# A change to a kernel

A Trainium2 kernel in raw Bass. Each change is traced through the code before it is run; then its result is given, and at the end why.

## The inputs

From the reference program:

~~~python
kernel_name = 'mk_lm_tower_d1_tok_ids256_r4_776507'
~~~

The reference program's inputs, by name, type and shape:

~~~text
x: int32 [8, 2048]
L0_tok_ple_table: float32 [32000, 512]
L0_attn_Wq_comp: float32 [64, 64]
L0_attn_Wkv_comp: float32 [64, 64]
L0_attn_Wqc: float32 [64, 48]
L0_attn_Wqr: float32 [64, 16]
L0_attn_Wkc: float32 [64, 48]
L0_attn_Wkr: float32 [64, 16]
L0_attn_Wv: float32 [64, 64]
L0_ffn_route_id: int32 [64]
L0_ffn_Wi: float32 [128, 64]
L0_ffn_bi: float32 [128]
L0_ffn_Wr: float32 [2, 16, 128, 128]
L0_ffn_br: float32 [2, 16, 128]
L0_ffn_Ws: float32 [2, 1, 128, 128]
L0_ffn_bs: float32 [2, 1, 128]
L0_ffn_Wo: float32 [64, 128]
L0_ffn_bo: float32 [64]
~~~

## The kernel

This version passes the check below. Parts that the changes do not touch are left out, as marked.

~~~python
from contextlib import ExitStack
import concourse.bass as bass
import numpy as np
from concourse import mybir
from concourse.alu_op_type import AluOpType as ALU
ACT = mybir.ActivationFunctionType
AX = mybir.AxisListType
F32 = mybir.dt.float32
F32R = mybir.dt.float32r
BF16 = mybir.dt.bfloat16
I32 = mybir.dt.int32
P = 128
D = 64
BATCH, SEQ = 8, 2048
VOCAB, HIDDEN = 32000, 512
SLICE = 3
ROPE = 16
HID, N_LAYERS, N_EXPERTS = 128, 2, 16
ROUTED = BATCH * SEQ // 64
EPS = 1e-5
TILES = SEQ // P
QB = 512
BLOCKS = SEQ // QB
TPB = QB // P
EW = N_LAYERS * HID + N_LAYERS
WOW = 96
NEG = -1e30
def attention_chunks():
    chunks = []
    for i in range(BLOCKS):
        for kt in range(0, TPB * i, 2):
            chunks.append((i, [(kt, 0, QB, 0, ""), (kt + 1, 0, QB, QB, "")]))
        k = TPB * i
        chunks.append((i, [(k, 0, 512, 0, "edge"), (k + 1, 128, 384, 512, "edge")]))
        chunks.append((i, [(k + 2, 256, 256, 0, "edge"), (k + 3, 256, 256, 256, "full+edge")]))
    return chunks
CHUNKS = attention_chunks()
NS = len(CHUNKS)
LAST = [max(n for n, ch in enumerate(CHUNKS) if ch[0] == i) for i in range(BLOCKS)]
PBUF = 3
DVE_ALONE = (5, 6)
LAG = 2
def max_pieces():
    return [(t, g) for t in range(TILES) for g in range(t // TPB + 1)]
PIECES = max_pieces()
NM = len(PIECES)
T_EVENTS = sorted(
# ... lines 48 to 51 left out
    + [(s, 1, "mT", c) for c, s in enumerate((12, 16, NS + 2, NS + 10))]
)
NT = len(T_EVENTS)
T_ORDER = [(k, c) for _, _, _, k, c in sorted((s % NS, pt, s >= NS, k, c) for s, pt, k, c in T_EVENTS)]
T_TAIL = [(k, c) for s, _, k, c in T_EVENTS if s >= NS]
MAX_AT = {10: 2, 11: 2, 13: 2, 14: 3, 15: 3}
MAX_AT.update({s: 2 for s in range(16, NS + 10)})
F_EVENTS = sorted(
    [(h // 2, h % 2, "attn", i) for i, h in enumerate((8, 16, 2, 4))]
    + [(min(h + 2 * j, 2 * NS - 1) // 2, min(h + 2 * j, 2 * NS - 1) % 2, k, c) for c, h in enumerate((19, 22, 29, 32))
       for j, k in enumerate(("x2T", "in", "mlp0", "mlp1", "out"))])
NF = len(F_EVENTS)
NF0 = 2
F_ORD = {(k, c): n for n, (_, _, k, c) in enumerate(F_EVENTS)}
F_ORD0 = {("attn", i): i for i in range(NF0)}
def tower_kernel(nc, ids, table, consts, rope, small, wi, wo, wr, ws, brt, bst, bi, bo, route, out):
    table_rows = table.rearrange("v (s d) -> (v s) d", d=D)
    out_v = out.rearrange("b (t p) d -> b p t d", p=P)
    with ExitStack() as ctx:
        def sb(name, shape, dt=F32):
            return ctx.enter_context(nc.sbuf_tensor(name, shape, dt))
        def bank(name, n=1):
            return ctx.enter_context(nc.psum_tensor(name, [P, 512 * n], F32))
        def sem(name):
            return ctx.enter_context(nc.semaphore(name))
        ident = sb("ident", [P, P])[:, :]
        conb = sb("conb", [P, 4 * P], BF16)
        identb, full_edge, edge, edge_q = conb[:, 0:P], conb[:, P:3 * P], conb[:, 2 * P:3 * P], conb[:, 3 * P:4 * P]
# ... lines 80 to 83 left out
        wi_h = sb("wi_h", [P, HID], F32R)
        wi_l = sb("wi_l", [P, HID], F32R)
        wo_sb = sb("wo_sb", [P, WOW])
        experts = sb("experts", [P, N_EXPERTS + 1, EW])
        bi_sb = sb("bi_sb", [P, 1])
# ... lines 89 to 96 left out
        G = [sb(f"G{n}", [P, TILES, D]) for n in range(2)]
# ... lines 98 to 100 left out
        XT = sb("XT", [P, QB])
        QK = sb("QK", [P, TPB, P])
        rt = sb("rt", [P, 2, TPB, 2, ROPE])
        QKs = sb("QKs", [P, TPB, 4 * D], F32R)
        QT = sb("QT", [P, QB], F32R)
        K1 = [sb(f"K1{n}", [P, SEQ], F32R) for n in range(2)]
        K2 = [sb(f"K2{n}", [P, SEQ], F32R) for n in range(2)]
        Q1 = [sb(f"Q1{n}", [P, SEQ], F32R) for n in range(2)]
        Q2 = [sb(f"Q2{n}", [P, SEQ], F32R) for n in range(2)]
        pm = [sb(f"pm{n}", [P, TPB, BLOCKS]) for n in range(2)]
        nm = [sb(f"nm{n}", [P, TPB]) for n in range(2)]
        mrow = sb("mrow", [TPB, P], F32R)
        prob_h = [sb(f"prob_h{n}", [P, 1024], F32R) for n in range(PBUF)]
        prob_l = [sb(f"prob_l{n}", [P, 1024], F32R) for n in range(PBUF)]
        prob = [sb(f"prob{n}", [P, 1024]) for n in range(2)]
# ... lines 116 to 120 left out
        YS = sb("YS", [P, QB])
# ... lines 122 to 124 left out
        H1b = sb("H1b", [P, TILES, D])
        X2s = sb("X2s", [P, TILES, P], F32R)
        X2T = sb("X2T", [P, QB], F32R)
        hid = [sb(f"hid{n}", [P, QB]) for n in range(3)]
        wexp = [sb(f"wexp{n}", [P, 2, EW]) for n in range(2)]
        O = [sb(f"O{n}", [P, TPB, D]) for n in range(2)]
        S = [bank(f"S{n}", 2) for n in range(2)]
        Y = bank("Y")
        M = bank("M")
        T = bank("T")
        F = bank("F")
# ... lines 136 to 142 left out
        hres_in = sem("hres_in")
# ... lines 144 to 155 left out
        mrow_in = sem("mrow_in")
# ... lines 157 to 162 left out
        m_full, m_free = sem("m_full"), sem("m_free")
        t_full, t_free = sem("t_full"), sem("t_free")
        f_full, f_free = sem("f_full"), sem("f_free")
        h1_done = sem("h1_done")
        h1b_ready = sem("h1b_ready")
        w_in = [sem(f"w_in{n}") for n in range(2)]
        out_dma = [sem(f"out_dma{n}") for n in range(2)]
        def due(n):
            return not isinstance(n, int) or n > 0
        def t_at(k, c, b):
            tail = (k, c) in T_TAIL
            if isinstance(b, int) and b == 0 and not tail:
                return [o for o in T_ORDER if o not in T_TAIL].index((k, c))
            n = T_ORDER.index((k, c))
            if isinstance(b, int) and b == BATCH - 1 and tail:
                n = T_TAIL.index((k, c))
            return NT * (b + tail) - len(T_TAIL) + n
        def f_at(k, c, it):
            if isinstance(it, int) and it == 0:
                return F_ORD0[k, c]
            n = F_ORD[k, c]
            if isinstance(it, int) and it == BATCH and k != "attn":
                n -= sum(1 for i in range(NF0) if F_ORD["attn", i] < n)
            return NF * it + (NF0 - NF) + n
        def piece_at(step, tail):
            s = step + NS * tail
            if s not in MAX_AT:
                return []
            first = sum(n for x, n in MAX_AT.items() if x < s)
            return list(range(first, first + MAX_AT[s]))
        def lagging(b, par, s, lag):
            return (b, par, s - lag) if s >= lag else (b - 1, 1 - par, s - lag + NS)
        def exists(b):
            return not isinstance(b, int) or 0 <= b < BATCH
        def cut(s):
            _, parts = CHUNKS[s]
            width = parts[-1][3] + parts[-1][2]
            return width, width if s in DVE_ALONE else width * 5 // 8
        def by_pool(b, s):
            return (NS - len(DVE_ALONE)) * b + sum(1 for m in range(s + 1) if m not in DVE_ALONE)
        def iteration(step_of, b, par):
            for s in range(NS):
                step_of(b, par, s)
        def run(eng, prologue, step_of):
            prologue()
            for b in (-2, -1, 0):
                iteration(step_of, b, b % 2)
            with eng.Fori(0, 3) as j:
                iteration(step_of, j * 2 + 1, 1)
                iteration(step_of, j * 2 + 2, 0)
            for b in (7, 8):
                iteration(step_of, b, b % 2)
        def on(b):
            if not isinstance(b, int):
                return True, True, True, True
            return 0 <= b < BATCH, 0 < b <= BATCH, -1 <= b < BATCH - 1, b < BATCH - 2
        block = ctx.enter_context(nc.Block())
        @block.sync
        def _(sp):
# ... lines 222 to 237 left out
            def step(b, par, s):
                attends, before, prepares, _ = on(b)
                if s == 0 and isinstance(b, int) and b == 0:
                    sp.wait_ge(ready, 4)
                if s == 13 and prepares:
                    if isinstance(b, int):
                        sp.wait_ge(gathered, 256 * (b + 2))
                    if due(b):
                        sp.wait_ge(h1b_ready, b)
                    sp.dma_start(H1[1 - par][:, :, :], G[1 - par][:, :, :]).then_inc(hres_in, 16)
                for (ev, _, k, c) in T_EVENTS:
                    if ev == s and prepares:
                        nb = b + 1
                        cols = slice(QB * c, QB * c + QB)
                        if k == "kT":
                            sp.wait_ge(t_free, t_at("kT", c, nb) + 1)
                            sp.dma_start(K2[1 - par][0:D, cols].bitcast(F32),
                                         K1[1 - par][0:D, cols].bitcast(F32)).then_inc(dup[c % 2], 16)
                        if k == "qT":
                            sp.wait_ge(t_free, t_at("qT", c, nb) + 1)
                            for dst, src in ((Q1[1 - par][0:D, cols], QT[D:P, :]), (Q1[1 - par][D:P, cols], QT[D:P, :]),
                                             (Q2[1 - par][0:D, cols], QT[0:D, :])):
                                sp.dma_start(dst.bitcast(F32), src.bitcast(F32)).then_inc(dup[c % 2], 16)
                    tail = ev - NS == s and attends
                    if (ev == s and prepares or tail) and k == "mT":
                        nb, q = (b, par) if tail else (b + 1, 1 - par)
                        sp.wait_ge(t_free, t_at("mT", c, nb) + 1)
                        sp.dma_start(Q2[q][D:D + 1, QB * c:QB * c + QB].bitcast(F32),
                                     mrow[:, :].bitcast(F32)).then_inc(mrow_in, 16)
                for (ev, _, k, c) in F_EVENTS:
                    if k == "x2T" and s == ev - 2 and before:
                        if c >= 2:
                            sp.wait_ge(f_free, f_at("mlp1", c - 2, b) + 1)
                        for r in range(2):
                            e = sp.value_load(route_e[0:1, bass.ds(8 * (b - 1) + 2 * c + r, 1)],
                                              min_val=0, max_val=N_EXPERTS)
                            sp.dma_start(wexp[c % 2][:, r, :], experts[:, bass.ds(e, 1), :].rearrange(
                                "p a n -> p (a n)")).then_inc(w_in[c % 2], 16)
                    if k == "out" and s == ev and before:
                        sp.wait_ge(f_free, f_at("out", c, b) + 1)
                        sp.dma_start(out_v[bass.ds(b - 1, 1), :, TPB * c:TPB * c + TPB, :].rearrange(
                            "a p t d -> (a p) t d"), O[c % 2][:, :, :]).then_inc(out_dma[c % 2], 16)
            run(sp, prologue, step)
            for n in range(2):
                sp.wait_ge(out_dma[n], 16 * (2 * BATCH + 1))
        @block.gpsimd
        def _(pool):
            def prologue():
                nc.gpsimd.memset(gate[:, :], 0.0)
                for n, x in enumerate((1.0 / D, EPS, -0.5)):
                    nc.gpsimd.memset(lnc[:, n:n + 1], x)
                nc.gpsimd.drain()
            def centre(n, src):
                p, st = nc.gpsimd, stat[n]
                p.tensor_tensor(st[:, 1, :], st[:, 0, :], lnc[:, 0:1].broadcast_to([P, TILES]), ALU.mult)
                p.drain()
                p.tensor_tensor(xn[n][:, :, :], src, st[:, 1, :].unsqueeze(2).broadcast_to([P, TILES, D]),
                                ALU.subtract).then_inc(ln_xc[n], 1)
            def normalise(n):
                p, st = nc.gpsimd, stat[n]
                for row, op in ((2, ALU.mult), (3, ALU.add), (4, ALU.pow)):
                    p.tensor_tensor(st[:, row + 1, :], st[:, row, :],
                                    lnc[:, row - 2:row - 1].broadcast_to([P, TILES]), op)
                    p.drain()
                p.tensor_tensor(xn[n][:, :, :], xn[n][:, :, :],
                                st[:, 5, :].unsqueeze(2).broadcast_to([P, TILES, D]), ALU.mult).then_inc(ln_x[n], 1)
            def step(b, par, s):
                attends, before, prepares, looks = on(b)
                lb, _, ls = lagging(b, par, s, 1)
                if exists(lb) and ls not in DVE_ALONE:
                    width, w = cut(ls)
                    pool.wait_ge(p_ready, NS * lb + ls + 1)
                    nc.gpsimd.tensor_tensor(prob_l[ls % PBUF][:, w:width], prob[ls % 2][:, w:width],
                                            prob_h[ls % PBUF][:, w:width].bitcast(F32),
                                            ALU.subtract).then_inc(pl_pool, 1)
                if s == 17 and looks:
                    pool.wait_ge(ln_sum[0], b + 3)
                    centre(0, G[par][:, :, :])
                if s == 19 and looks:
                    pool.wait_ge(ln_var[0], b + 3)
                    normalise(0)
                for (ev, _, k, c) in T_EVENTS:
                    if k == "proj" and ev == s and prepares:
                        nb = b + 1
                        pool.wait_ge(t_free, t_at("proj", c, nb) + 1)
                        r = QK[:, :, :].rearrange("p t (a d) -> p t a d", a=2)[:, :, :, D - ROPE:D]
                        cos, sin = (rope_sb[:, n, TPB * c:TPB * c + TPB] for n in range(2))
                        for half in range(2):
                            nc.gpsimd.tensor_tensor(rt[:, 1, :, :, half::2], r[:, :, :, 1 - half::2],
                                                    sin[:, :, :, half::2], ALU.mult)
                        nc.gpsimd.tensor_tensor(rt[:, 0], r, cos, ALU.mult).then_inc(turned, 1)
                        pool.wait_ge(turned, 4 * nb + c + 1)
                        nc.gpsimd.tensor_tensor(r, rt[:, 0], rt[:, 1], ALU.add).then_inc(roped, 1)
                if s == 2 and before:
                    pool.wait_ge(ln_sum[1], b)
                    centre(1, H1[1 - par][:, :, :])
                if s == 5 and before:
                    pool.wait_ge(ln_var[1], b)
                    normalise(1)
                if s == 1 and looks:
                    pool.wait_ge(rows_ready, b + 3)
                    if due(16 * (b + 1)):
                        pool.wait_ge(hres_in, 16 * (b + 1))
                    nc.gpsimd.tensor_tensor(gate[:, :], gate[:, :], gate[:, :], ALU.mult)
                if 1 <= s <= TILES and looks:
                    nc.gpsimd.indirect_dma_start(
                        out=G[par][:, s - 1, :], out_offset=None, in_=table_rows,
                        in_offset=bass.IndirectOffsetOnAxis(ap=rows_now[:, s - 1:s], axis=0),
                    ).then_inc(gathered, 16)
                if s == 12 and before:
                    pool.wait_ge(h1_done, 4 * b)
                    if not isinstance(b, int) or b > 1:
                        pool.wait_ge(f_free, f_at("out", 3, b - 1) + 1)
                    nc.gpsimd.tensor_tensor(H1b[:, :, :], H1[1 - par][:, :, :],
                                            bo_sb[:, :].unsqueeze(1).broadcast_to([P, TILES, D]),
                                            ALU.add).then_inc(h1b_ready, 1)
            run(pool, prologue, step)
        @block.scalar
        def _(act):
            def prologue():
                pass
            def relu(dst, src, bias):
                return nc.scalar.activation(dst, src, ACT.Relu, bias=bias)
            def step(b, par, s):
# ... lines 362 to 373 left out
                for point in range(2):
                    if point == 1 and attends:
                        if due(n - 1):
                            act.wait_ge(pl_dve, n - 1)
                            act.wait_ge(pl_pool, by_pool(b, s - 2) if s >= 2 else by_pool(b - 1, s - 2 + NS))
                        nc.scalar.activation(prob[s % 2][:, 0:width], S[s % 2][:, 0:width],
                                             ACT.Exp).then_inc(p_ready, 1)
                    lb, _, ls = lagging(b, par, s, LAG)
                    if point == 1 and exists(lb) and ls in LAST:
                        act.wait_ge(p_used, NS * lb + ls + 1)
                        nc.scalar.activation(YS[:, :], Y[:, :], ACT.Copy).then_inc(y_free, 1)
                    for (ev, pt, k, c) in T_EVENTS:
                        tail = ev - NS == s and attends
                        if pt != point or not (ev == s and prepares or tail):
                            continue
                        nb, q = (b, par) if tail else (b + 1, 1 - par)
                        act.wait_ge(t_full, t_at(k, c, nb) + 1)
                        cols = slice(QB * c, QB * c + QB)
                        if k == "xT":
# ... lines 393 to 397 left out
                        if k == "qT":
                            if due(64 * (2 * nb + (c + 1) // 2)):
                                act.wait_ge(dup[(c + 1) % 2], 64 * (2 * nb + (c + 1) // 2))
                            ins = nc.scalar.activation(QT[:, :], T[:, :], ACT.Copy)
                        if k == "mT":
                            if due(16 * (4 * nb + c)):
                                act.wait_ge(mrow_in, 16 * (4 * nb + c))
                            ins = nc.scalar.activation(mrow[:, :], T[0:TPB, 0:P], ACT.Copy, scale=-1.0)
                        ins.then_inc(t_free, 1)
                    for (ev, pt, k, c) in F_EVENTS:
                        if pt != point or ev != s or not before or k in ("attn", "out"):
                            continue
                        act.wait_ge(f_full, f_at(k, c, b) + 1)
                        if k == "x2T":
                            ins = nc.scalar.activation(X2T[:, :], F[:, :], ACT.Copy)
                        if k == "in":
                            ins = relu(hid[0][:, :], F[:, :], bi_sb[:, 0:1])
                        if k in ("mlp0", "mlp1"):
                            layer = int(k[3])
                            for r in range(2):
                                ins = relu(hid[layer + 1][:, ROUTED * r:ROUTED * r + ROUTED],
                                           F[:, ROUTED * r:ROUTED * r + ROUTED],
                                           wexp[c % 2][:, r, 2 * HID + layer:2 * HID + layer + 1])
                        ins.then_inc(f_free, 1)
                if s == 2 and prepares:
                    act.wait_ge(ln_x[0], b + 2)
                    if due(NS * b):
                        act.wait_ge(p_used, NS * b)
                    nc.scalar.activation(Xs[1 - par][:, :, 0:D], xn[0][:, :, :], ACT.Copy).then_inc(ln_h[0], 1)
                if s == 3 and before:
                    act.wait_ge(ln_xc[1], b)
# ... lines 429 to 440 left out
        def _(pe):
            def prologue():
                pe.wait_ge(load, 16 * 5)
                pe.wait_ge(ready, 2)
                nc.tensor.matmul(T[:, P:P + D], sm[:, 0:P], sm[:, 256:320], start=True, stop=True)
                nc.tensor.matmul(T[:, P + D:2 * P], sm[:, P:2 * P], sm[:, 320:384], start=True, stop=True)
                nc.tensor.matmul(T[:, 2 * P:2 * P + D], smc[:, :], sm[:, 384:448], start=True,
                                 stop=True).then_inc(folded, 1)
                pe.wait_ge(ready, 3)
            def scores(b, par, s):
                n = NS * b + s
                i, parts = CHUNKS[s]
                if due(n - 1):
                    pe.wait_ge(p_ready, n - 1)
                if s == 0:
                    for d in dup:
                        pe.wait_ge(d, 128 * (b + 1))
                    pe.wait_ge(mrow_in, 16 * (4 * b + 2))
                if s == LAST[1] + 1:
                    pe.wait_ge(mrow_in, 16 * (4 * b + 3))
                if s == LAST[2] + 1:
                    pe.wait_ge(mrow_in, 16 * (4 * b + 4))
                for kt, q0, w, col, mask in parts:
                    dst = S[s % 2][:, col:col + w]
                    qs = slice(QB * i + q0, QB * i + q0 + w)
                    ks = slice(P * kt, P * kt + P)
                    nc.tensor.matmul(dst, K1[par][:, ks], Q1[par][:, qs], start=True, stop=False)
                    ins = nc.tensor.matmul(dst, K2[par][:, ks], Q2[par][:, qs], start=False, stop=not mask)
                    if mask == "edge":
                        ins = nc.tensor.matmul(dst[:, 0:P], identb, edge, start=False, stop=True)
                    if mask == "full+edge":
                        ins = nc.tensor.matmul(dst, identb, full_edge, start=False, stop=True)
                ins.then_inc(s_full, 1)
            def values(b, par, s):
                i, parts = CHUNKS[s]
                first = s == 0 or CHUNKS[s - 1][0] != i
                pe.wait_ge(ph_ready, NS * b + s + 1)
                if s == 0:
                    pe.wait_ge(ones_in, b + 1)
                if first:
                    if due(4 * b + i):
                        pe.wait_ge(y_free, 4 * b + i)
                for low in range(2):
                    if low:
                        pe.wait_ge(pl_dve, NS * b + s + 1)
                        pe.wait_ge(pl_pool, by_pool(b, s))
                    for n, (kt, q0, w, col, _) in enumerate(parts):
                        last = s in LAST and n == len(parts) - 1 and low == 1
                        ins = nc.tensor.matmul(Y[:, q0:q0 + w], Xs[par][:, kt, :],
                                               (prob_l if low else prob_h)[s % PBUF][:, col:col + w],
                                               start=first and n == 0 and low == 0, stop=last)
                ins.then_inc(p_used, 1)
            def turn(k, c, nb, q):
                at = t_at(k, c, nb)
                if due(at):
                    pe.wait_ge(t_free, at)
                for j in range(TPB):
                    t = TPB * c + j
                    dst = T[:, P * j:P * j + P]
                    if k == "xT":
                        if j == 0 and c == 0:
                            pe.wait_ge(ln_l[0], nb + 1)
                        ins = nc.tensor.transpose(dst, Xs[q][:, t, :].bitcast(F32), ident)
                    if k == "proj":
                        if j == 0:
                            pe.wait_ge(t_free, t_at("xT", c, nb) + 1)
                        ins = nc.tensor.matmul(dst, XT[:, P * j:P * j + P], wqk[:, :], start=True, stop=True)
                    if k == "kT":
                        if j == 0:
                            pe.wait_ge(split, 4 * nb + c + 1)
                        ins = nc.tensor.transpose(dst, QKs[:, j, 2 * D:4 * D].bitcast(F32), ident)
                    if k == "qT":
                        ins = nc.tensor.transpose(dst, QKs[:, j, 0:2 * D].bitcast(F32), ident)
                if k == "mT":
                    pe.wait_ge(nm_ready, 4 * nb + c + 1)
                    ins = nc.tensor.transpose(T[0:TPB, 0:P], nm[c % 2][:, :], ident)
                ins.then_inc(t_full, 1)
            def piece(n, nb, q):
                t, g = PIECES[n]
                c = t // TPB
                if t % TPB == 0 and g == 0:
                    pe.wait_ge(dup[c % 2], 64 * (2 * nb + c // 2 + 1))
                if due(NM * nb + n):
                    pe.wait_ge(m_free, NM * nb + n)
                w = min(QB, P * (t + 1) - QB * g)
                last = g == c
                nc_w = max(w, 2 * P)
                ins = nc.tensor.matmul(M[:, 0:nc_w], Q1[q][:, P * t:P * t + P],
                                       K1[q][:, QB * g:QB * g + nc_w], start=True, stop=not last)
                if last:
                    ins = nc.tensor.matmul(M[:, w - P:w], identb, edge_q, start=False, stop=True)
                ins.then_inc(m_full, 1)
            def mlp(k, c, b):
                if due(f_at(k, c, b)):
                    pe.wait_ge(f_free, f_at(k, c, b))
                if k == "attn":
                    pe.wait_ge(y_free, 4 * b + c + 1 if c < NF0 else 4 * b + c - 3)
                    for j in range(TPB):
                        ins = nc.tensor.matmul(F[:, P * j:P * j + P], YS[:, P * j:P * j + P], wv[:, :],
                                               start=True, stop=True)
                if k == "x2T":
                    if c == 0:
                        pe.wait_ge(ln_l[1], b)
                    for j in range(TPB):
                        ins = nc.tensor.transpose(F[:, P * j:P * j + P], X2s[:, TPB * c + j, :].bitcast(F32), ident)
                if k == "in":
                    pe.wait_ge(f_free, f_at("x2T", c, b) + 1)
                    nc.tensor.matmul(F[:, :], wi_h[:, :], X2T[:, :], start=True, stop=False)
                    ins = nc.tensor.matmul(F[:, :], wi_l[:, :], X2T[:, :], start=False, stop=True)
                if k in ("mlp0", "mlp1"):
                    layer = int(k[3])
                    pe.wait_ge(f_free, f_at("in" if layer == 0 else "mlp0", c, b) + 1)
                    if layer == 0:
                        pe.wait_ge(w_in[c % 2], 32 * (2 * (b - 1) + c // 2 + 1))
                    for r in range(2):
                        cols = slice(ROUTED * r, ROUTED * r + ROUTED)
                        ins = nc.tensor.matmul(F[:, cols], wexp[c % 2][:, r, HID * layer:HID * layer + HID],
                                               hid[layer][:, cols], start=True, stop=True)
                if k == "out":
                    pe.wait_ge(f_free, f_at("mlp1", c, b) + 1)
                    for j in range(TPB):
                        ins = nc.tensor.matmul(F[:, P * j:P * j + WOW], hid[2][:, P * j:P * j + P],
                                               wo_sb[:, :], start=True, stop=True)
                ins.then_inc(f_full, 1)
            def step(b, par, s):
                attends, before, prepares, _ = on(b)
                if s == 0 and isinstance(b, int) and b == 0:
                    pe.wait_ge(ready, 4)
                if attends:
                    scores(b, par, s)
                todo = [(n, b + 1, 1 - par) for n in piece_at(s, 0)] if prepares else []
                todo += [(n, b, par) for n in piece_at(s, 1)] if attends else []
                half = (len(todo) + 1) // 2
                for point in range(2):
                    if point == 1:
                        lb, lpar, ls = lagging(b, par, s, LAG)
                        if exists(lb):
                            values(lb, lpar, ls)
                    now = todo[half:] if point else todo[:half]
                    if now:
                        piece(*now.pop(0))
                    for (ev, pt, k, c) in T_EVENTS:
                        if pt == point and ev == s and prepares:
                            turn(k, c, b + 1, 1 - par)
                        if pt == point and ev - NS == s and attends:
                            turn(k, c, b, par)
                    if now:
                        piece(*now.pop(0))
                    for (ev, pt, k, c) in F_EVENTS:
                        if pt == point and ev == s and (attends if k == "attn" and c < NF0 else before):
                            mlp(k, c, b)
            run(pe, prologue, step)
        @block.vector
        def _(dve):
# ... lines 595 to 654 left out
            def sums(n, which, src):
                nc.vector.tensor_reduce(stat[n][:, 2 * which, :], src, AX.X, ALU.add).then_inc(
                    (ln_sum if which == 0 else ln_var)[n], 1)
            def low_part(n, xs):
                nc.vector.tensor_tensor(xs[:, :, D:P], xn[n][:, :, :], xs[:, :, 0:D].bitcast(F32),
                                        ALU.subtract).then_inc(ln_l[n], 1)
            def reduce_piece(n, nb):
                t, g = PIECES[n]
                c = t // TPB
                w = min(QB, P * (t + 1) - QB * g)
                dve.wait_ge(m_full, NM * nb + n + 1)
                nc.vector.tensor_reduce(pm[c % 2][:, t % TPB, g:g + 1], M[:, 0:w], AX.X, ALU.max).then_inc(m_free, 1)
                if t % TPB == TPB - 1 and g == c:
                    nc.vector.drain()
                    nc.vector.tensor_reduce(nm[c % 2][:, :], pm[c % 2][:, :, 0:c + 1], AX.X, ALU.max).then_inc(nm_ready, 1)
                    nc.vector.drain()
            def step(b, par, s):
# ... lines 672 to 675 left out
                if s == 0 and looks and not (isinstance(b, int) and b == -2):
                    if due(256 * (b + 2)):
                        dve.wait_ge(gathered, 256 * (b + 2))
                    v.tensor_copy(rows_now[:, :], rows_all[:, bass.ds(TILES * (b + 2), TILES)]).then_inc(rows_ready, 1)
                if s == 17 and looks:
                    dve.wait_ge(gathered, 256 * (b + 3))
                    sums(0, 0, G[par][:, :, :])
                if s == 19 and looks:
                    dve.wait_ge(ln_sq[0], b + 3)
                    sums(0, 1, xn[1][:, :, :])
                todo = [(n, b + 1) for n in piece_at(s, 0)] if prepares else []
                todo += [(n, b) for n in piece_at(s, 1)] if attends else []
                half = (len(todo) + 1) // 2
                for point in range(2):
                    for one in (todo[half:] if point else todo[:half]):
                        reduce_piece(*one)
                    lb, _, ls = lagging(b, par, s, 1)
                    if point == 0 and s == 3 and prepares:
                        dve.wait_ge(ln_h[0], b + 2)
                        low_part(0, Xs[1 - par])
                    if point == 0 and exists(lb):
                        _, w = cut(ls)
                        dve.wait_ge(p_ready, NS * lb + ls + 1)
                        v.tensor_tensor(prob_l[ls % PBUF][:, 0:w], prob[ls % 2][:, 0:w],
                                        prob_h[ls % PBUF][:, 0:w].bitcast(F32),
                                        ALU.subtract).then_inc(pl_dve, 1)
                    for (ev, pt, k, c) in T_EVENTS:
                        if point == 0 or not prepares:
                            continue
                        if k == "proj" and ev + 1 == s:
# ... lines 706 to 715 left out
                            dve.wait_ge(t_full, t_at("xT", 3, b + 1) + 1)
                            v.memset(Xs[1 - par][:, :, D - 1:D].bitcast(F32), 1.0)
                            v.memset(Xs[1 - par][:, :, P - 1:P].bitcast(F32), 0.0).then_inc(ones_in, 1)
                    for (ev, pt, k, c) in F_EVENTS:
                        if pt != point or ev != s:
                            continue
                        if k == "attn" and (attends if c < NF0 else before):
                            hb, q = (b, par) if c < NF0 else (b - 1, 1 - par)
                            tiles = slice(TPB * c, TPB * c + TPB)
                            dve.wait_ge(f_full, f_at(k, c, b) + 1)
                            dve.wait_ge(hres_in, 16 * (hb + 1))
                            f = F[:, :].rearrange("p (t n) -> p t n", n=P)
# ... lines 728 to 732 left out
                            v.tensor_tensor(H1[q][:, tiles, :], att[:, :, :], H1[q][:, tiles, :],
                                            ALU.add).then_inc(h1_done, 1)
                        if k == "out" and before:
                            dve.wait_ge(f_full, f_at(k, c, b) + 1)
                            dve.wait_ge(h1b_ready, b)
                            dve.wait_ge(out_dma[c % 2], 16 * (2 * (b - 1) + c // 2 + 1))
                            f = F[:, :].rearrange("p (t n) -> p t n", n=P)
                            v.tensor_tensor(O[c % 2][:, :, :], f[:, :, 0:D], H1b[:, TPB * c:TPB * c + TPB, :],
                                            ALU.add).then_inc(f_free, 1)
                if s == 8 and before:
                    dve.wait_ge(ln_h[1], b)
                    low_part(1, X2s)
# ... lines 745 to 751 left out
_DTYPES = {"float32": F32, "int32": I32}
# ... lines 753 to 757 left out
    half = ROPE // 2
# ... lines 759 to 766 left out
def kernel(**inputs):
# ... lines 768 to 794 left out
    for name, v in arrays.items():
        v = np.ascontiguousarray(v)
        feeds[f"in_{name}"] = v
        args.append(nc.dram_tensor(f"in_{name}", v.shape, _DTYPES[v.dtype.name], kind="ExternalInput").ap())
    args.append(nc.dram_tensor("out_0", (BATCH, SEQ, D), F32, kind="ExternalOutput").ap())
# ... lines 800 to 803 left out
~~~

## The check

Each version is built for the chip and then run in the instruction-level simulator with its race detector on. The run must end, and the outputs must be finite and agree with the reference within bounds. A version can fail by a data race, a semaphore race, a deadlock, NaN or inf, wrong values, a read of memory that it has not written, or a refusal by the build. The simulator fills memory that was never written with NaN and refuses most reads of bytes that still belong to an earlier tile.

## Change 1, to the kernel above

~~~diff
--- before.py
+++ after.py
@@ -52,15 +52,21 @@
     + [(s, 1, "mT", c) for c, s in enumerate((12, 16, NS + 2, NS + 10))]
 )
 NT = len(T_EVENTS)
+T_FIRST = sorted([e for e in T_EVENTS if e[2] != "mT"] + [(15, 1, "mT", 0), (18, 1, "mT", 1)])
 T_ORDER = [(k, c) for _, _, _, k, c in sorted((s % NS, pt, s >= NS, k, c) for s, pt, k, c in T_EVENTS)]
 T_TAIL = [(k, c) for s, _, k, c in T_EVENTS if s >= NS]
 MAX_AT = {10: 2, 11: 2, 13: 2, 14: 3, 15: 3}
 MAX_AT.update({s: 2 for s in range(16, NS + 10)})
+MAX_FIRST = {13: 2, 14: 2, 16: 4, 17: 4, 18: 4, 19: 4}
+assert sum(MAX_FIRST.values()) == sum(n for s, n in MAX_AT.items() if s < NS)
 F_EVENTS = sorted(
     [(h // 2, h % 2, "attn", i) for i, h in enumerate((8, 16, 2, 4))]
     + [(min(h + 2 * j, 2 * NS - 1) // 2, min(h + 2 * j, 2 * NS - 1) % 2, k, c) for c, h in enumerate((19, 22, 29, 32))
        for j, k in enumerate(("x2T", "in", "mlp0", "mlp1", "out"))])
 NF = len(F_EVENTS)
+USES = ("x2T", "in", "mlp0", "mlp1", "out")
+F_LAST = [(1, 0, "attn", 2), (2, 0, "attn", 3)] + [(9 + 2 * j, 0, k, c) for j, k in enumerate(USES)
+                                                  for c in range(BLOCKS)]
 NF0 = 2
 F_ORD = {(k, c): n for n, (_, _, k, c) in enumerate(F_EVENTS)}
 F_ORD0 = {("attn", i): i for i in range(NF0)}
@@ -125,7 +131,7 @@
         H1b = sb("H1b", [P, TILES, D])
         X2s = sb("X2s", [P, TILES, P], F32R)
         X2T = sb("X2T", [P, QB], F32R)
-        hid = [sb(f"hid{n}", [P, QB]) for n in range(3)]
+        hid = [sb(f"hid{n}", [P, QB]) for n in range(2)]
         wexp = [sb(f"wexp{n}", [P, 2, EW]) for n in range(2)]
         O = [sb(f"O{n}", [P, TPB, D]) for n in range(2)]
         S = [bank(f"S{n}", 2) for n in range(2)]
@@ -163,6 +169,7 @@
         m_full, m_free = sem("m_full"), sem("m_free")
         t_full, t_free = sem("t_full"), sem("t_free")
         f_full, f_free = sem("f_full"), sem("f_free")
+        o_free = sem("o_free")
         h1_done = sem("h1_done")
         h1b_ready = sem("h1b_ready")
         w_in = [sem(f"w_in{n}") for n in range(2)]
@@ -172,24 +179,42 @@
         def t_at(k, c, b):
             tail = (k, c) in T_TAIL
             if isinstance(b, int) and b == 0 and not tail:
-                return [o for o in T_ORDER if o not in T_TAIL].index((k, c))
+                return [(k_, c_) for _, _, k_, c_ in T_FIRST].index((k, c))
             n = T_ORDER.index((k, c))
             if isinstance(b, int) and b == BATCH - 1 and tail:
                 n = T_TAIL.index((k, c))
             return NT * (b + tail) - len(T_TAIL) + n
+        def t_events(it):
+            return T_FIRST if isinstance(it, int) and it == -1 else T_EVENTS
+        def is_last(it):
+            return isinstance(it, int) and it == BATCH
+        def f_events(it):
+            return F_LAST if is_last(it) else F_EVENTS
+        def mlp_buffers(c, it):
+            if not is_last(it):
+                return F[:, :], X2T[:, :], hid[c % 2][:, :], wexp[c % 2][:, :, :]
+            cols = slice(QB * (c % 2), QB * (c % 2) + QB)
+            w = wexp[c][:, :, :] if c < 2 else G[c - 2][:, :, :].rearrange("p t d -> p (t d)")[
+                :, 0:2 * EW].rearrange("p (r n) -> p r n", r=2)
+            return S[c // 2][:, cols], prob_h[c // 2][:, cols], prob[c // 2][:, cols], w
         def f_at(k, c, it):
             if isinstance(it, int) and it == 0:
                 return F_ORD0[k, c]
-            n = F_ORD[k, c]
-            if isinstance(it, int) and it == BATCH and k != "attn":
-                n -= sum(1 for i in range(NF0) if F_ORD["attn", i] < n)
+            n = [(k_, c_) for _, _, k_, c_ in f_events(it)].index((k, c))
             return NF * it + (NF0 - NF) + n
-        def piece_at(step, tail):
-            s = step + NS * tail
-            if s not in MAX_AT:
-                return []
-            first = sum(n for x, n in MAX_AT.items() if x < s)
-            return list(range(first, first + MAX_AT[s]))
+        def piece_at(table, s):
+            first = sum(n for x, n in table.items() if x < s)
+            return list(range(first, first + table.get(s, 0)))
+        def pieces(b, s):
+            attends, _, prepares, _ = on(b)
+            own = piece_at(MAX_FIRST if isinstance(b, int) and b == -1 else MAX_AT, s)
+            return ([(n, b + 1, False) for n in own] if prepares else []) + (
+                [(n, b, True) for n in piece_at(MAX_AT, NS + s)] if attends else [])
+        first_banks = [M[:, :]] + [S[n][:, QB * m:QB * m + QB] for n in range(2) for m in range(2)]
+        def max_bank(n, nb):
+            if isinstance(nb, int) and nb == 0 and n < sum(MAX_FIRST.values()):
+                return first_banks[n % 5], 5
+            return M[:, :], 1
         def lagging(b, par, s, lag):
             return (b, par, s - lag) if s >= lag else (b - 1, 1 - par, s - lag + NS)
         def exists(b):
@@ -245,7 +270,7 @@
                     if due(b):
                         sp.wait_ge(h1b_ready, b)
                     sp.dma_start(H1[1 - par][:, :, :], G[1 - par][:, :, :]).then_inc(hres_in, 16)
-                for (ev, _, k, c) in T_EVENTS:
+                for (ev, _, k, c) in t_events(b):
                     if ev == s and prepares:
                         nb = b + 1
                         cols = slice(QB * c, QB * c + QB)
@@ -264,17 +289,23 @@
                         sp.wait_ge(t_free, t_at("mT", c, nb) + 1)
                         sp.dma_start(Q2[q][D:D + 1, QB * c:QB * c + QB].bitcast(F32),
                                      mrow[:, :].bitcast(F32)).then_inc(mrow_in, 16)
-                for (ev, _, k, c) in F_EVENTS:
+                for (ev, _, k, c) in f_events(b):
                     if k == "x2T" and s == ev - 2 and before:
-                        if c >= 2:
+                        if is_last(b):
+                            if c == 2:
+                                sp.wait_ge(hres_in, 16 * BATCH)
+                        elif c >= 2:
                             sp.wait_ge(f_free, f_at("mlp1", c - 2, b) + 1)
                         for r in range(2):
                             e = sp.value_load(route_e[0:1, bass.ds(8 * (b - 1) + 2 * c + r, 1)],
                                               min_val=0, max_val=N_EXPERTS)
-                            sp.dma_start(wexp[c % 2][:, r, :], experts[:, bass.ds(e, 1), :].rearrange(
+                            sp.dma_start(mlp_buffers(c, b)[3][:, r, :], experts[:, bass.ds(e, 1), :].rearrange(
                                 "p a n -> p (a n)")).then_inc(w_in[c % 2], 16)
                     if k == "out" and s == ev and before:
-                        sp.wait_ge(f_free, f_at("out", c, b) + 1)
+                        if is_last(b):
+                            sp.wait_ge(o_free, c + 1)
+                        else:
+                            sp.wait_ge(f_free, f_at("out", c, b) + 1)
                         sp.dma_start(out_v[bass.ds(b - 1, 1), :, TPB * c:TPB * c + TPB, :].rearrange(
                             "a p t d -> (a p) t d"), O[c % 2][:, :, :]).then_inc(out_dma[c % 2], 16)
             run(sp, prologue, step)
@@ -316,7 +347,7 @@
                 if s == 19 and looks:
                     pool.wait_ge(ln_var[0], b + 3)
                     normalise(0)
-                for (ev, _, k, c) in T_EVENTS:
+                for (ev, _, k, c) in t_events(b):
                     if k == "proj" and ev == s and prepares:
                         nb = b + 1
                         pool.wait_ge(t_free, t_at("proj", c, nb) + 1)
@@ -382,7 +413,7 @@
                     if point == 1 and exists(lb) and ls in LAST:
                         act.wait_ge(p_used, NS * lb + ls + 1)
                         nc.scalar.activation(YS[:, :], Y[:, :], ACT.Copy).then_inc(y_free, 1)
-                    for (ev, pt, k, c) in T_EVENTS:
+                    for (ev, pt, k, c) in t_events(b):
                         tail = ev - NS == s and attends
                         if pt != point or not (ev == s and prepares or tail):
                             continue
@@ -404,20 +435,21 @@
                                 act.wait_ge(mrow_in, 16 * (4 * nb + c))
                             ins = nc.scalar.activation(mrow[:, :], T[0:TPB, 0:P], ACT.Copy, scale=-1.0)
                         ins.then_inc(t_free, 1)
-                    for (ev, pt, k, c) in F_EVENTS:
+                    for (ev, pt, k, c) in f_events(b):
                         if pt != point or ev != s or not before or k in ("attn", "out"):
                             continue
                         act.wait_ge(f_full, f_at(k, c, b) + 1)
+                        bank, x2t, h, w = mlp_buffers(c, b)
                         if k == "x2T":
-                            ins = nc.scalar.activation(X2T[:, :], F[:, :], ACT.Copy)
+                            ins = nc.scalar.activation(x2t, bank, ACT.Copy)
                         if k == "in":
-                            ins = relu(hid[0][:, :], F[:, :], bi_sb[:, 0:1])
+                            ins = relu(h, bank, bi_sb[:, 0:1])
                         if k in ("mlp0", "mlp1"):
                             layer = int(k[3])
                             for r in range(2):
-                                ins = relu(hid[layer + 1][:, ROUTED * r:ROUTED * r + ROUTED],
-                                           F[:, ROUTED * r:ROUTED * r + ROUTED],
-                                           wexp[c % 2][:, r, 2 * HID + layer:2 * HID + layer + 1])
+                                cols = slice(ROUTED * r, ROUTED * r + ROUTED)
+                                ins = relu(h[:, cols], bank[:, cols],
+                                           w[:, r, 2 * HID + layer:2 * HID + layer + 1])
                         ins.then_inc(f_free, 1)
                 if s == 2 and prepares:
                     act.wait_ge(ln_x[0], b + 2)
@@ -520,19 +552,21 @@
                 c = t // TPB
                 if t % TPB == 0 and g == 0:
                     pe.wait_ge(dup[c % 2], 64 * (2 * nb + c // 2 + 1))
-                if due(NM * nb + n):
-                    pe.wait_ge(m_free, NM * nb + n)
+                bank, since = max_bank(n, nb)
+                if due(NM * nb + n - since + 1):
+                    pe.wait_ge(m_free, NM * nb + n - since + 1)
                 w = min(QB, P * (t + 1) - QB * g)
                 last = g == c
                 nc_w = max(w, 2 * P)
-                ins = nc.tensor.matmul(M[:, 0:nc_w], Q1[q][:, P * t:P * t + P],
+                ins = nc.tensor.matmul(bank[:, 0:nc_w], Q1[q][:, P * t:P * t + P],
                                        K1[q][:, QB * g:QB * g + nc_w], start=True, stop=not last)
                 if last:
-                    ins = nc.tensor.matmul(M[:, w - P:w], identb, edge_q, start=False, stop=True)
+                    ins = nc.tensor.matmul(bank[:, w - P:w], identb, edge_q, start=False, stop=True)
                 ins.then_inc(m_full, 1)
             def mlp(k, c, b):
-                if due(f_at(k, c, b)):
+                if due(f_at(k, c, b)) and not (is_last(b) and k != "attn"):
                     pe.wait_ge(f_free, f_at(k, c, b))
+                bank, x2t, h, w = mlp_buffers(c, b)
                 if k == "attn":
                     pe.wait_ge(y_free, 4 * b + c + 1 if c < NF0 else 4 * b + c - 3)
                     for j in range(TPB):
@@ -542,24 +576,24 @@
                     if c == 0:
                         pe.wait_ge(ln_l[1], b)
                     for j in range(TPB):
-                        ins = nc.tensor.transpose(F[:, P * j:P * j + P], X2s[:, TPB * c + j, :].bitcast(F32), ident)
+                        ins = nc.tensor.transpose(bank[:, P * j:P * j + P], X2s[:, TPB * c + j, :].bitcast(F32), ident)
                 if k == "in":
                     pe.wait_ge(f_free, f_at("x2T", c, b) + 1)
-                    nc.tensor.matmul(F[:, :], wi_h[:, :], X2T[:, :], start=True, stop=False)
-                    ins = nc.tensor.matmul(F[:, :], wi_l[:, :], X2T[:, :], start=False, stop=True)
+                    nc.tensor.matmul(bank, wi_h[:, :], x2t, start=True, stop=False)
+                    ins = nc.tensor.matmul(bank, wi_l[:, :], x2t, start=False, stop=True)
                 if k in ("mlp0", "mlp1"):
                     layer = int(k[3])
                     pe.wait_ge(f_free, f_at("in" if layer == 0 else "mlp0", c, b) + 1)
                     if layer == 0:
-                        pe.wait_ge(w_in[c % 2], 32 * (2 * (b - 1) + c // 2 + 1))
+                        pe.wait_ge(w_in[c % 2], 64 * BATCH if is_last(b) else 32 * (2 * (b - 1) + c // 2 + 1))
                     for r in range(2):
                         cols = slice(ROUTED * r, ROUTED * r + ROUTED)
-                        ins = nc.tensor.matmul(F[:, cols], wexp[c % 2][:, r, HID * layer:HID * layer + HID],
-                                               hid[layer][:, cols], start=True, stop=True)
+                        ins = nc.tensor.matmul(bank[:, cols], w[:, r, HID * layer:HID * layer + HID],
+                                               h[:, cols], start=True, stop=True)
                 if k == "out":
                     pe.wait_ge(f_free, f_at("mlp1", c, b) + 1)
                     for j in range(TPB):
-                        ins = nc.tensor.matmul(F[:, P * j:P * j + WOW], hid[2][:, P * j:P * j + P],
+                        ins = nc.tensor.matmul(bank[:, P * j:P * j + WOW], h[:, P * j:P * j + P],
                                                wo_sb[:, :], start=True, stop=True)
                 ins.then_inc(f_full, 1)
             def step(b, par, s):
@@ -568,8 +602,7 @@
                     pe.wait_ge(ready, 4)
                 if attends:
                     scores(b, par, s)
-                todo = [(n, b + 1, 1 - par) for n in piece_at(s, 0)] if prepares else []
-                todo += [(n, b, par) for n in piece_at(s, 1)] if attends else []
+                todo = [(n, nb, par if left else 1 - par) for n, nb, left in pieces(b, s)]
                 half = (len(todo) + 1) // 2
                 for point in range(2):
                     if point == 1:
@@ -579,14 +612,14 @@
                     now = todo[half:] if point else todo[:half]
                     if now:
                         piece(*now.pop(0))
-                    for (ev, pt, k, c) in T_EVENTS:
+                    for (ev, pt, k, c) in t_events(b):
                         if pt == point and ev == s and prepares:
                             turn(k, c, b + 1, 1 - par)
                         if pt == point and ev - NS == s and attends:
                             turn(k, c, b, par)
-                    if now:
-                        piece(*now.pop(0))
-                    for (ev, pt, k, c) in F_EVENTS:
+                    for one in now:
+                        piece(*one)
+                    for (ev, pt, k, c) in f_events(b):
                         if pt == point and ev == s and (attends if k == "attn" and c < NF0 else before):
                             mlp(k, c, b)
             run(pe, prologue, step)
@@ -663,7 +696,7 @@
                 c = t // TPB
                 w = min(QB, P * (t + 1) - QB * g)
                 dve.wait_ge(m_full, NM * nb + n + 1)
-                nc.vector.tensor_reduce(pm[c % 2][:, t % TPB, g:g + 1], M[:, 0:w], AX.X, ALU.max).then_inc(m_free, 1)
+                nc.vector.tensor_reduce(pm[c % 2][:, t % TPB, g:g + 1], max_bank(n, nb)[0][:, 0:w], AX.X, ALU.max).then_inc(m_free, 1)
                 if t % TPB == TPB - 1 and g == c:
                     nc.vector.drain()
                     nc.vector.tensor_reduce(nm[c % 2][:, :], pm[c % 2][:, :, 0:c + 1], AX.X, ALU.max).then_inc(nm_ready, 1)
@@ -683,12 +716,11 @@
                 if s == 19 and looks:
                     dve.wait_ge(ln_sq[0], b + 3)
                     sums(0, 1, xn[1][:, :, :])
-                todo = [(n, b + 1) for n in piece_at(s, 0)] if prepares else []
-                todo += [(n, b) for n in piece_at(s, 1)] if attends else []
+                todo = pieces(b, s)
                 half = (len(todo) + 1) // 2
                 for point in range(2):
-                    for one in (todo[half:] if point else todo[:half]):
-                        reduce_piece(*one)
+                    for n, nb, _ in (todo[half:] if point else todo[:half]):
+                        reduce_piece(n, nb)
                     lb, _, ls = lagging(b, par, s, 1)
                     if point == 0 and s == 3 and prepares:
                         dve.wait_ge(ln_h[0], b + 2)
@@ -699,7 +731,7 @@
                         v.tensor_tensor(prob_l[ls % PBUF][:, 0:w], prob[ls % 2][:, 0:w],
                                         prob_h[ls % PBUF][:, 0:w].bitcast(F32),
                                         ALU.subtract).then_inc(pl_dve, 1)
-                    for (ev, pt, k, c) in T_EVENTS:
+                    for (ev, pt, k, c) in t_events(b):
                         if point == 0 or not prepares:
                             continue
                         if k == "proj" and ev + 1 == s:
@@ -716,7 +748,7 @@
                             dve.wait_ge(t_full, t_at("xT", 3, b + 1) + 1)
                             v.memset(Xs[1 - par][:, :, D - 1:D].bitcast(F32), 1.0)
                             v.memset(Xs[1 - par][:, :, P - 1:P].bitcast(F32), 0.0).then_inc(ones_in, 1)
-                    for (ev, pt, k, c) in F_EVENTS:
+                    for (ev, pt, k, c) in f_events(b):
                         if pt != point or ev != s:
                             continue
                         if k == "attn" and (attends if c < NF0 else before):
@@ -736,9 +768,9 @@
                             dve.wait_ge(f_full, f_at(k, c, b) + 1)
                             dve.wait_ge(h1b_ready, b)
                             dve.wait_ge(out_dma[c % 2], 16 * (2 * (b - 1) + c // 2 + 1))
-                            f = F[:, :].rearrange("p (t n) -> p t n", n=P)
+                            f = mlp_buffers(c, b)[0].rearrange("p (t n) -> p t n", n=P)
                             v.tensor_tensor(O[c % 2][:, :, :], f[:, :, 0:D], H1b[:, TPB * c:TPB * c + TPB, :],
-                                            ALU.add).then_inc(f_free, 1)
+                                            ALU.add).then_inc(o_free if is_last(b) else f_free, 1)
                 if s == 8 and before:
                     dve.wait_ge(ln_h[1], b)
                     low_part(1, X2s)
~~~

### Trace

1. Hunks in order.
- Tables: adds `T_FIRST`, `MAX_FIRST`, `USES` and `F_LAST`.
- `hid`: three buffers become two.
- New semaphore `o_free`.
- Helpers: `t_at`, `f_at` and `piece_at` change; `t_events`, `f_events`, `is_last`, `mlp_buffers`, `pieces` and `max_bank` are new. The last iteration uses S banks, `prob_h`, `prob`, `wexp` and `G`; the first batch's maxima use M and four S banks.
- sync: event tables, expert loads into G, `hres_in` wait, `o_free` wait.
- gpsimd: event table.
- scalar: event tables, relu targets `h`.
- tensor: `piece` bank and wait distance, `mlp` operands and waits, `w_in` total, loop over `now`.
- vector: reduce source, piece list, tables, `out` source and semaphore.

2. Constants. CHUNKS holds 2+4+6+8, so NS=20 and LAST=[1,5,11,19]. PIECES holds 4+8+12+16=40. `MAX_AT` gives 12+28=40, of which 12+8=20 lie before step 20. `MAX_FIRST` gives 2+2+16=20, so the assert holds. With NT=20 (16 turns and 4 mT), `T_FIRST` has 18 entries. For batch 1 `t_at` counts from the base 20-2=18, which agrees.

3. Does mT move ahead of its maximum? First-batch pieces are 0,1 at s=13; 2,3 at 14; 4-7 at 16; 8-11 at 17; 12-15 at 18; 16-19 at 19. mT0 at (15,1) needs piece 3 and mT1 at (18,1) needs piece 11. Both come earlier. `pieces(0, s)` takes 20,21 at s=0 and 22,23 at s=1, and mT2 stays at step 2 of b=0. No piece runs earlier than in the old table, so its `dup` wait is no harder.

4. `f_at` at it=8: 24*8-22=170 events precede. attn2, attn3 are 170, 171; x2T 172-175; in 176-179; mlp0 180-183; mlp1 184-187; out 188-191. The tensor queue emits `f_full` in that order. `f_free` gets 170, then two from attn, then sixteen from scalar. `out` now increments `o_free`, and no later wait needs it on `f_free`. Pool's `f_at("out", 3, 7) + 1` is 168-22+23+1=170, as it should be.

5. `hid` in place: mlp0 reads `h`, `f_full` fires on its last matmul, and scalar then overwrites `h`. The Trainium skill's TensorE page says matmuls complete in program order, so both halves are read by then. For c=0 and c=2, `out` 0 at (13,1) precedes `in` 2 at (15,1) on the same queue, and scalar waits for the latter's `f_full`.

6. Last MLP buffers. x2T c writes `S[c//2]` half c%2, one bank per c. The last exps of batch 7 precede `y_free` 32, which attn 3 waited for at b=8. `prob_h` and `prob` readers on DVE and Pool raise `pl_dve` and `pl_pool`, awaited by `values` before x2T. `in` overwrites a bank only after `f_free` of that x2T. Operand dtypes stay F32R by F32R and F32 by F32. G[0] and G[1] hold 1024 words against 516 needed.

7. May G still be read when experts are loaded? Batch 7's residual copy is the eighth, giving `hres_in` 128, and sync waits `16 * BATCH`=128 before c=2. The gather statistics on G[1] at b=5 precede Pool's `h1b_ready` 6, awaited by sync at b=6. For wexp, sync waited for `out` 3 of batch 6 at b=7, s=19. `w_in` is 64 per iteration over 8, so the wait of 512 is the full total of all in-flight loads.

8. Output: `o_free` reaches 1 to 4 in DVE order. DVE c=2 waits `out_dma[0]` 16*(14+1+1)=256, which the DMA of c=0 gives; that DMA needs only `o_free` 1. There is no cycle.

9. Ring of five banks. Piece n waits `m_free` n-4, and the previous user n-5 has been reduced when the count is n-4. Piece 5 waits 1; piece 19 waits 15. Piece 20 returns to M with `since`=1 and waits 20; M's previous user was 15. Within the ring every reuse is ordered.

10. Who else writes the borrowed banks? `scores(0, 0, 0)` writes `S[0][:, 0:512]` and `S[0][:, 512:896]`. `first_banks[1]` and `[2]` are exactly those halves. Their last users are piece 16 (16%5=1) and piece 17 (17%5=2), both issued at s=19 of b=-1 and read by DVE `tensor_reduce`.

11. Which wait orders those reads before the scores? For b=0, s=0: n-1=-1, so `p_ready` is not awaited. `dup` 128 covers kT/qT transfers. `mrow_in` 32 covers mT0 and mT1; mT1 needs `nm_ready` 2, which follows piece 11 only. The pieces at s=19 wait `m_free` 12, 13, 14 and 15, so when scores issues, DVE is known to have finished only 15 reduces. Piece 20's wait of 20 comes after `scores` in `step`. PE therefore may write S[0] while DVE reads pieces 16 and 17.

12. Could another wait close it? `ready` 4 would do so only if DVE raised it after the s=19 reduces; its increment is in left-out lines. `split` of c=3 would only do so if its step were 19; the turn times (lines 48 to 51) are left out. The piece timetable of `MAX_AT` (c=2 at 16) suggests c=3's split lies before that. No printed wait gives `m_free` 18 or more.

13. S[1] is different: scores at s=1 follows piece 20 at s=0, whose wait of 20 orders pieces 18 and 19. S[0] alone stays open. The PSUM page warns that a PE write and a DVE read on one bank and quadrant collide, and that the chip does not stall for them.

14. Could the new loop `for one in now` block? At point 1 of s=16..19, PE issues one piece, the turns, then the second; DVE reduces both before its split. A kT turn in the same step as its split at point 1 would then wait in a cycle. That needs a kT at (proj+1, 1) with step at least 16; the times are left out, so this is only possible. mT1 at (18,1) needs work from s=17 only and is safe.

15. Weighing: the last-iteration changes, G reuse and counters close. The riskiest access is the first score matmul into S[0] after the borrowed maxima of pieces 16 and 17, with no printed wait on `m_free`. A data race on PSUM is forecast; a cycle from the piece order ranks second.

Verdict before the run: it fails with a data race (chance of passing: 27 in 100).

### Result

The version failed with a data race.

~~~text
PsumBankConflict: PSUM bank conflict (core 0): PE WRITE(S0) and the earlier DVE READ(S0) both use PSUM bank 0, partitions 0-31, and nothing orders them: the earlier instruction is DVE instruction #73 and engine PE is only synchronized with DVE instructions through #70.
Prior Instruction I-6034 : DVE TensorReduce wait:S[m_full]>=17 out=[dt.float32@pm0_set+5:[[16, 128], [1, 1]]] in=[dt.float32@S0_set:[[1024, 128], [1, 512]]] op=AluOpType.max axis=AxisListType.X  update:S[m_free]++1
Current Instruction I-3149 :  PE Matmult wait:S[mrow_in]>=32 out=[dt.float32@S0_set:[[1024, 128], [1, 512]]] in=[dt.float32r@Q10_set:[[2048, 128], [1, 512]], dt.float32r@K10_set:[[2048, 128], [1, 128]]] start_tensor_calc=True stop_tensor_calc=False tile_size=(128, 128) tile_position=(0, 0) 
~~~

## Trying a fix

Step 11 found this: DVE #73, waiting `m_full` 17, reads piece 16 in S0, while the PE matmul waits only `mrow_in` 32 and knows DVE through #70. `scores` needs `m_free` 18; 20 also covers S[1] without relying on piece 20.

~~~diff
--- before.py
+++ after.py
@@ -601,4 +601,5 @@
                 if s == 0 and isinstance(b, int) and b == 0:
                     pe.wait_ge(ready, 4)
+                    pe.wait_ge(m_free, sum(MAX_FIRST.values()))
                 if attends:
                     scores(b, par, s)
~~~

The wait for 20 precedes `scores(0, 0, 0)`, so all four borrowed banks are read before any score writes. PE has issued pieces 0 to 19, and DVE reduces them at b=-1, likely without needing work of b=0, so no cycle is expected. The failed run reached these scores, which weakens step 14's concern. The last iteration's borrowed buffers remain the main risk of a hidden second fault. Chance of passing: 83 in 100.

The patched version passed the check.

The run confirms that the wait for 20 closes the race and brings no deadlock, in the simulator; the patched version was not run on a chip. The patch cures the fault. A count of 18 would do for `S[0]`; with 20 the first scores give up overlap with the reduces of pieces 18 and 19, which use `S[1]`. No other printed place needs mending.

## Why change 1 failed

The rule comes from the Trainium skill's PSUM page: a TensorE write and a VectorE read of one bank and quadrant have to be ordered. Before the change the maxima used only `M`, whose every reuse waits on `m_free`; `scores` had `S` to itself on TensorE, guarded by `p_ready`. On a chip overlapping accesses collide without a stall, and a late reduce could take wrong values.

The trace in hindsight. The forecast was right, by the true cause. Steps 10 and 11 decided it, and they hold. Step 12 rested on left-out lines (`ready`, `split`, turn times); the message settles that nothing there orders the pair. Step 14's possible cycle also leaned on unprinted times. The patched version keeps the same piece order and ends, so that cycle does not exist. Its pass also agrees with steps 6 to 8 on the last iteration's borrowed buffers, in the simulator.

To carry over. When a phase borrows PSUM banks in a ring, check the first access by the banks' usual owner, since the ring's last wait leaves up to ring-length reads open. Here the owner's own wait was also skipped on its first trip by `due`.
